# A change to a kernel

A Trainium2 kernel in raw Bass. Each change is traced through the code before it is run; then its result is given, and at the end why.

## The inputs

From the reference program:

~~~python
kernel_name = 'mk_xattn_ffn_d1_seqx_r8_a53ef8'
~~~

The reference program's inputs, by name, type and shape:

~~~text
x: float32 [16, 256, 128]
ctx_1024: float32 [16, 64, 128]
mask_BxS2_ik0: int32 [16, 64]
L0_xattn_Wq: float32 [128, 128]
L0_xattn_Wk: float32 [128, 128]
L0_xattn_Wv: float32 [128, 128]
L0_xattn_Wo: float32 [128, 128]
L0_ffn_gate_w: float32 [8, 128]
L0_ffn_wi_gate: float32 [8, 512, 128]
L0_ffn_wi_up: float32 [8, 512, 128]
L0_ffn_wo: float32 [8, 128, 512]
~~~

## The kernel

This version passes the check below. Parts that the changes do not touch are left out, as marked.

~~~python
from contextlib import ExitStack
import concourse.bass as bass
import numpy as np
from concourse import mybir
F32 = mybir.dt.float32
F32R = mybir.dt.float32r
BF16 = mybir.dt.bfloat16
I32 = mybir.dt.int32
U32 = mybir.dt.uint32
ALU = mybir.AluOpType
ACT = mybir.ActivationFunctionType
AX = mybir.AxisListType
P = 128
B, LQ, LK, D = 16, 256, 64, 128
HEADS, DPH = 16, 8
GROUPS, HG = 4, 4
TOKENS = B * LQ
TILES = TOKENS // P
E, F, TOPK = 8, 512, 2
CAP = int(TOKENS / E * 1.25)
ESLOTS = TOPK * CAP
SLOTS = E * ESLOTS
STILES = ESLOTS // P
ROW = 132
EPS = 1e-5
BIG = float(2.0 ** 127)
SCALE = DPH ** -0.5
ONE_ROW = 96
NROW = ONE_ROW + 1 + HEADS
FT = F // P
CHUNKS = [(0, 4), (4, 3), (7, 3)]
KBUF = 4
VROW = 2 * 144
BLOCKS = [(0, 3), (3, 4), (7, 3), (10, 2), (12, 1), (13, 1), (14, 1), (15, 1)]
ROUTED = {first + n + 2: m for m, (first, n) in enumerate(BLOCKS)}
POINTS = [(0,), (1,), (2,), (3,), (4,), (5,), (), (), (), (6, 7), (8, 9), (10, 11, 12, 13, 14, 15)]
DRAIN = [(), (0, 1, 2, 3, 4, 5), (), (), (6, 7, 8, 9, 10, 11, 12, 13, 14, 15), (), (), (), (), (), (), ()]
SENDS = {6: 2, 7: 2, 8: 1, 9: 1, 10: 3, 11: 3, 12: 2, 13: 3, 14: 3, 15: 3, 16: 3, 17: 2, 18: 2, 19: 2}
WARM = 36
PLACED = 16 * 4 * HG
C_IDENT = 0
C_KMASK = C_IDENT + P
C_VMASK = C_KMASK + GROUPS * HG
C_ORDER = C_VMASK + 2 * P
C_BASE = C_ORDER + E
C_LIMIT = C_BASE + TOPK * E
C_TRASH = C_LIMIT + TOPK
C_TOKEN = C_TRASH + TILES * TOPK
C_TRI = C_TOKEN + TILES
NCONST = C_TRI + P
# ... lines 51 to 76 left out
def program(nc, x, ctx, mask, wq, wk, wv, wo, gate, wgu, wdn, const, empty, zeros, out):
    slots = nc.dram_tensor("slots", [SLOTS + TOPK * TOKENS, ROW], F32, kind="Internal").ap()
    x_t = x.rearrange("(t p) d -> p t d", p=P)
    out_t = out[0:TOKENS, :].rearrange("(t p) d -> p t d", p=P)
    with ExitStack() as stack:
        def sb(name, shape, dt=F32, where=stack):
            return where.enter_context(nc.sbuf_tensor(name, shape, dt))
        def sem(name):
            return stack.enter_context(nc.semaphore(name))
        X = sb("X", [P, TILES, D])
        C = sb("C", [P, NCONST])
        W_RAW = [sb(f"w_raw{v}", [P, 2 * F + FT * D]) for v in range(2)]
        W_HI = [sb(f"w_hi{v}", [P, 2 * F], F32R) for v in range(2)]
        W_LO = [sb(f"w_lo{v}", [P, 2 * F], F32R) for v in range(2)]
        XL = [sb(f"xl{v}", [P, STILES, ROW]) for v in range(2)]
        IDX = [sb(f"idx{v}", [P, STILES], I32) for v in range(2)]
        part1 = ExitStack()
        def s1(name, shape, dt=F32):
            return sb(name, shape, dt, part1)
        TRI = s1("tri", [P, P], BF16)
        ONES = s1("ones", [P, P], BF16)
        CTX = s1("ctx", [P, B, LK])
        CTXM = s1("ctxm", [P, B, LK])
        CTX_HI = s1("ctx_hi", [P, B * LK], F32R)
        CTX_LO = s1("ctx_lo", [P, B * LK], F32R)
        MASKI = s1("maski", [P, B, LK], I32)
        MASKF = s1("maskf", [P, B, LK])
        ANY = s1("any", [P, B])
        NW = D + GROUPS * 96
        WQK = s1("wqk", [P, NW])
        WQK_HI = s1("wqk_hi", [P, NW], F32R)
        WQK_LO = s1("wqk_lo", [P, NW], F32R)
        SEL_HI = s1("sel_hi", [P, GROUPS, 3, 32], F32R)
        SEL_LO = s1("sel_lo", [P, GROUPS, 3, 32], F32R)
        WV = s1("wv", [P, D])
        WO = s1("wo", [P, D])
        GATE = s1("gate", [P, E])
        KC = s1("kc", [P, B, GROUPS, LK])
        V2 = s1("v2", [P, B, VROW])
        STATS = s1("stats", [P, TILES, 6])
        MV = s1("mv", [P, TILES, 2])
        VE = s1("ve", [P, TILES])
        RSTD = s1("rstd", [P, TILES])
        HALF = s1("half", [P, TILES])
        XN = [s1(f"xn{v}", [P, 2, D]) for v in range(2)]
        XT_HI = [s1(f"xt_hi{v}", [P, LQ], F32R) for v in range(2)]
        XT_LO = [s1(f"xt_lo{v}", [P, LQ], F32R) for v in range(2)]
        Q_HI = s1("q_hi", [P, LQ], F32R)
        Q_LO = s1("q_lo", [P, LQ], F32R)
        QS = [s1(f"qs{v}", [P, GROUPS, LQ], F32R) for v in range(2)]
        KS = s1("ks", [P, KBUF, GROUPS, HG * LK], F32R)
        MNEG = [s1(f"mneg{v}", [P, 2, 1 + HEADS]) for v in range(2)]
        PROBS = [s1(f"probs{v}", [P, GROUPS, 2, LQ]) for v in range(2)]
        LOGD = s1("logd", [P, LQ])
        GUESS = s1("guess", [P, LQ])
        ERR = s1("err", [P, LQ])
        RNEG = s1("rneg", [P, LQ])
        AT = s1("at", [P, LQ])
# ... lines 135 to 138 left out
        RALL = s1("rall", [P, TILES, ROW])
        X2T = [s1(f"x2t{v}", [P, LQ]) for v in range(2)]
        LOGIT = s1("logit", [P, TILES, E])
        R3 = s1("r3", [P, 8, TOPK * E])
        BEST = s1("best", [P, 8, 8])
        WHICH = s1("which", [P, 8, 8], U32)
        OH = s1("oh", [P, 8, TOPK, E], BF16)
        SEEN = s1("seen", [P, TOPK * E], BF16)
        ADDED = s1("added", [P, TOPK * E])
        DELTA = s1("delta", [P, 8])
        EXPD = s1("expd", [P, 8])
        DEN = s1("den", [P, 8])
        LIMIT = s1("limit", [P, 8, TOPK])
        PAST = s1("past", [P, 8, TOPK], I32)
        TRASH = s1("trash", [P, TILES, TOPK], I32)
        SLOT = s1("slot", [P, TILES, TOPK], I32)
        part1.close()
        part2 = ExitStack()
        def s2(name, shape, dt=F32):
            return sb(name, shape, dt, part2)
        EX_HI = [s2(f"ex_hi{v}", [P, ESLOTS], F32R) for v in range(2)]
        EX_LO = [s2(f"ex_lo{v}", [P, ESLOTS], F32R) for v in range(2)]
        SG = [s2(f"sg{v}", [P, 512]) for v in range(2)]
        H = [s2(f"h{v}", [P, FT, 512]) for v in range(2)]
        YS = [s2(f"ys{v}", [P, 4, D]) for v in range(2)]
        part2.close()
        BANK = [stack.enter_context(nc.psum_tensor(f"bank{i}", [P, 512], F32)) for i in range(8)]
        MX, ST, QP, DEN_PS, M0, M1 = BANK[0:2], BANK[2:4], BANK[4], BANK[5], BANK[6], BANK[7]
        OUT_PS = ST[1]
        K_PS = [MX[0], MX[1], QP, DEN_PS]
        GATE_PS, UP_PS, TB, Y_PS = BANK[0:2], BANK[2:4], BANK[4:6], BANK[6:8]
        const_in, mask_in, ctx_in, w_in = sem("const_in"), sem("mask_in"), sem("ctx_in"), sem("w_in")
# ... lines 171 to 173 left out
        raw_in = [sem(f"raw_in{v}") for v in range(2)]
# ... lines 175 to 198 left out
        w_hi_ready, w_ready = sem("w_hi_ready"), sem("w_ready")
        tb_full, ex_hi_ready, ex_ready, idx_ready = sem("tb_full"), sem("ex_hi_ready"), sem("ex_ready"), sem("idx_ready")
        g_full, u_full = sem("g_full"), sem("u_full")
        sg_ready, h_ready, dn_full, y_ready = sem("sg_ready"), sem("h_ready"), sem("dn_full"), sem("y_ready")
        returned = [sem(f"returned{v}") for v in range(2)]
        spare_in, stored = sem("spare_in"), sem("stored")
        IDENT = C[:, C_IDENT:C_IDENT + P]
        KMASK = C[:, C_KMASK:C_VMASK]
        VMASK = C[:, C_VMASK:C_ORDER].rearrange("p (s g c) -> p s g c", s=2, g=GROUPS)
        def over_batches(eng, step):
            for i in range(-1, B + 4):
                step(0, i)
        def ranks_of(m):
            return DEN_PS if BLOCKS[m][0] + BLOCKS[m][1] + 2 < B else MX[0]
        def has(it, off, ahead):
            return not isinstance(it, int) or 0 <= off + ahead < B
        def wait(eng, s, value):
            if not isinstance(value, int) or value > 0:
                eng.wait_ge(s, value)
        def held(eng, value):
            return value if isinstance(value, int) else eng.to_reg(value)
        def over_experts(eng, pair):
            pair(0, False)
            with eng.Fori(1, E // 2 - 1) as it:
                pair(it, False)
            pair(E // 2 - 1, True)
        RETURNS = [[sum(CHUNKS[m % 3][1] for m in range(n) if m % 2 == w) for w in range(2)] for n in range(7)]
        def first_rows(eng, c):
            t0, nt = CHUNKS[c]
            eng.dma_start(XL[0][:, t0:t0 + nt, :], slots[t0 * P:(t0 + nt) * P, :].rearrange("(t p) c -> p t c", p=P)).then_inc(xl_first[c], 16)
        def rows_loaded(eng, v, loads):
            if v == 0:
                wait(eng, xl_in[0], 16 * (loads - 1))
            else:
                eng.wait_ge(xl_in[1], 16 * loads)
        block = stack.enter_context(nc.Block())
        @block.sync
        def _(sp):
# ... lines 237 to 242 left out
            sp.dma_start(X[:, 0:8, :], x_t[:, 0:8, :]).then_inc(x_in[0], 16)
            sp.dma_start(C[:], const).then_inc(const_in, 16)
            sp.dma_start(WV[:], wv).then_inc(w_in, 16)
            for q in range(1, 4):
# ... lines 247 to 256 left out
            for v in range(2):
                sp.dma_start(W_RAW[v][:, 0:2 * F], wgu[v]).then_inc(raw_in[v], 16)
                sp.dma_start(W_RAW[v][:, 2 * F:], wdn[v]).then_inc(raw_in[v], 16)
            sp.wait_ge(k_used, 8)
            sp.wait_ge(ext_in, 64)
            def place_keys(j):
                b = slice(2 * j, 2 * j + 2)
                to = slice(2 * j % KBUF, 2 * j % KBUF + 2)
                done = keys_in[j % 2]
                sp.wait_ge(st_full, 4 * (2 * j - 2))
                for part in range(4):
                    for h in range(HG):
                        rows = slice(32 * part + DPH * h, 32 * part + DPH * h + DPH) if part < 3 else slice(ONE_ROW, ONE_ROW + 1)
                        sp.dma_start(KS[rows, to, :, h * LK:(h + 1) * LK].bitcast(F32), KC[rows, b, :, :]).then_inc(done, 16)
            def store_sums(i):
                sp.wait_ge(x1_ready, i + 1)
                sp.dma_start(out_t[:, 2 * i:2 * i + 2, :], X[:, 2 * i:2 * i + 2, :]).then_inc(stored, 16)
# ... lines 274 to 284 left out
            def pair(it, last):
                for v in range(2):
                    if last:
                        continue
                    sp.wait_ge(y_ready, 6 * it + 3 * v + 3)
                    e = 2 * it + (v + 2)
                    sp.dma_start(W_RAW[v][:, 0:2 * F], wgu[bass.ds(e, 1)].rearrange("a p f -> (a p) f")).then_inc(raw_in[v], 16)
                    sp.dma_start(W_RAW[v][:, 2 * F:], wdn[bass.ds(e, 1)].rearrange("a p f -> (a p) f")).then_inc(raw_in[v], 16)
                    sp.dma_start(XL[v][:], slots[bass.ds(e * ESLOTS, ESLOTS), :].rearrange("(t p) c -> p t c", p=P)
                                 ).then_inc(xl_in[v], 16)
            over_experts(sp, pair)
            sp.wait_ge(stored, 16 * B)
            sp.wait_ge(spare_in, 16)
            for w in range(2):
                sp.wait_ge(returned[w], 16 * 10 * (E // 2))
        @block.gpsimd
        def _(pool):
            nc.gpsimd.memset(KC[ONE_ROW:, :, :, :], 1.0).then_inc(pool_setup, 1)
            for v in range(2):
                ins = nc.gpsimd.memset(QS[v][ONE_ROW:ONE_ROW + 1, :, :].bitcast(F32), 1.0)
            ins.then_inc(pool_setup, 1)
            pool.wait_ge(pool_setup, 2)
            nc.gpsimd.memset(HALF[:], -0.5)
            nc.gpsimd.memset(ONES[:], 1.0)
            for v in range(2):
                nc.gpsimd.memset(MNEG[v][:], 1.0)
            nc.gpsimd.memset(RALL[:, :, D:ROW], 0.0)
            nc.gpsimd.memset(V2[:], 0.0).then_inc(v2_clear, 1)
            nc.gpsimd.memset(SEL_HI[:, :, 1, :].bitcast(F32), 0.0)
            nc.gpsimd.memset(SEL_LO[:].bitcast(F32), 0.0).then_inc(pool_setup, 1)
            pool.wait_ge(pool_setup, 3)
            pool.wait_ge(const_in, 16)
            ident_g = IDENT.rearrange("p (g c) -> p g c", g=GROUPS)
            for part, sel in ((0, SEL_HI), (2, SEL_HI), (1, SEL_LO)):
                ins = nc.gpsimd.tensor_copy(sel[:, :, part, :], ident_g)
            ins.then_inc(pool_setup, 1)
            nc.gpsimd.tensor_copy(TRI[:], C[:, C_TRI:C_TRI + P])
            nc.gpsimd.tensor_copy(SEEN[:], C[:, C_BASE:C_LIMIT])
            nc.gpsimd.tensor_copy(TRASH[:].rearrange("p t k -> p (t k)"), C[:, C_TRASH:C_TOKEN])
            nc.gpsimd.tensor_copy(RALL[:, :, D + 2], C[:, C_TOKEN:C_TOKEN + TILES]).then_inc(pool_setup, 1)
            def inverse_deviation(part, tiles):
                pool.wait_ge(ve_ready, part)
                nc.gpsimd.tensor_tensor(RSTD[:, tiles], VE[:, tiles], HALF[:, tiles], ALU.pow).then_inc(rstd_ready, 1)
            inverse_deviation(1, slice(0, 8))
            pool.wait_ge(const_in, 16)
            pool.wait_ge(k_used, 8)
            pool.wait_ge(ext_in, 64)
            def spread_keys(i):
                nc.gpsimd.tensor_tensor(
                    KS[0:NROW, i].rearrange("p g (h k) -> p g h k", h=HG),
                    KC[0:NROW, i].unsqueeze(2).to_broadcast([NROW, GROUPS, HG, LK]),
                    KMASK[0:NROW].rearrange("p (g h) -> p g h", g=GROUPS).unsqueeze(3).to_broadcast([NROW, GROUPS, HG, LK]),
                    ALU.mult).then_inc(ks_ready, 1)
            def inverse_deviation2(it, off):
                i, u = 2 * it + off, off % 2
                wait(pool, ve2_ready, i - 1)
                nc.gpsimd.tensor_tensor(RSTD2[u][:], VE2[u][:], HALF[:, 0:2], ALU.pow).then_inc(rstd2_ready, 1)
            def milestone(off, n):
                if off >= B:
                    return
                if n == 2:
                    pool.wait_ge(m_ready, 4 * off + 3)
                elif n == 3:
                    pool.wait_ge(at_ready, off)
                elif n == 4:
                    pool.wait_ge(x1_ready, off)
                elif n == 5 and off + 1 < B:
                    pool.wait_ge(m_ready, 4 * off + 5)
            def send(tile, off, n):
                for k in range(TOPK):
                    milestone(off, n + k)
                    nc.gpsimd.indirect_dma_start(
                        out=slots[:, :], out_offset=bass.IndirectOffsetOnAxis(ap=SLOT[:, tile, k:k + 1], axis=0),
                        in_=RALL[:, tile, :], in_offset=None).then_inc(sent[k], 16)
            def step(it, off):
                if has(it, off, -2):
# ... lines 361 to 367 left out
                for tile in range(first, first + SENDS.get(off, 0)):
                    if tile == 0:
                        pool.wait_ge(filled, 16 * E)
                    for m, (b0, n) in enumerate(BLOCKS):
                        if tile == 2 * b0:
                            pool.wait_ge(slot_ready, m + 1)
                    send(tile, off, TOPK * (tile - first))
            over_batches(pool, step)
            def split_weights(e, v, loads):
                loaded, used = held(pool, 32 * loads), held(pool, 12 * e - 12)
                pool.wait_ge(const_in, 16)
                pool.wait_ge(raw_in[v], loaded)
                wait(pool, u_full, used)
                nc.gpsimd.tensor_copy(W_HI[v][:], W_RAW[v][:, 0:2 * F]).then_inc(w_hi_ready, 1)
                pool.wait_ge(w_hi_ready, e + 1)
                nc.gpsimd.tensor_tensor(W_LO[v][:], W_RAW[v][:, 0:2 * F], W_HI[v][:].bitcast(F32), ALU.subtract
                                        ).then_inc(w_ready, 1)
            def pair(it, last):
                for v in range(2):
                    if not (last and v == 1) and not (isinstance(it, int) and it == 0 and v == 0):
                        split_weights(2 * it + (v + 1), 1 - v, it + (v + 1))
                    for w in range(2):
                        wait(pool, returned[w], 160 * it + 16 * RETURNS[3 * v][w])
                    for c, (t0, nt) in enumerate(CHUNKS):
                        n = 3 * v + c
                        rows = held(pool, 6 * it + (n + 1))
                        pool.wait_ge(stored, 16 * B)
                        pool.wait_ge(y_ready, rows)
                        for t in range(nt):
                            j = t0 + t
                            nc.gpsimd.indirect_dma_start(
                                out=out[:, :],
                                out_offset=bass.IndirectOffsetOnAxis(ap=IDX[v][:, j:j + 1], axis=0),
                                in_=YS[n % 2][:, t, :], in_offset=None, compute_op=ALU.add).then_inc(returned[n % 2], 16)
            pool.wait_ge(spare_in, 16)
            over_experts(pool, pair)
        @block.scalar
        def _(act):
            nc.scalar.preload_act_table_set("natural_log_exp_and_others")
            act.wait_ge(wqk_in, 32)
            nc.scalar.copy(WQK_HI[:], WQK[:]).then_inc(wsplit, 1)
            act.wait_ge(setup, 3)
            nc.scalar.copy(CTX_HI[:], CTXM[:].rearrange("p b k -> p (b k)")).then_inc(ctx_split, 1)
            for n in range(8):
                g, half = n // 2, n % 2
                act.wait_ge(k_full, n + 1)
                nc.scalar.copy(KC[0:96, 8 * half:8 * half + 8, g, :].bitcast(F32R),
                               K_PS[n % 4][0:96, :].rearrange("p (b k) -> p b k", k=LK)).then_inc(k_hi, 1)
            def exps(it, off, c, j):
                i = 2 * it + (off + c)
                act.wait_ge(st_full, 4 * i + (j + 1))
                if j == 0:
                    wait(act, pv_full, i - 1)
                nc.scalar.activation(PROBS[(off + c) % 2][:, j].rearrange("p s q -> p (s q)"), ST[j % 2][:], ACT.Exp
                                     ).then_inc(p_ready, 1)
            def weights_of(m):
                tiles = 2 * BLOCKS[m][1]
                act.wait_ge(delta_ready, m + 1)
                nc.scalar.activation(EXPD[:, 0:tiles], DELTA[:, 0:tiles], ACT.Exp).then_inc(expd_ready, 1)
            def keep_values(n):
                act.wait_ge(v_full, n + 1)
                act.wait_ge(v2_clear, 1)
                for half in range(2):
                    rows = slice(LK * half, LK * half + LK)
                    to = V2[rows, 4 * n:4 * n + 4].rearrange("p b (s x) -> p b s x", s=2)[:, :, :, DPH * half:DPH * half + D]
                    ins = nc.scalar.copy(to.rearrange("p b s (g c) -> p b s g c", g=GROUPS)[:, :, :, :, 0:DPH],
                                         ST[n % 2][rows, :].rearrange("p (b g s f e) -> p b s g f e", b=4, g=GROUPS, s=2, f=2)[:, :, :, :, half, :])
                ins.then_inc(v_used, 1)
            def stack_queries(it, off, h):
                i, u = 2 * it + off, off % 2
                act.wait_ge(sel_full, 2 * i + (3 + h))
                if h == 0:
                    wait(act, st_full, 4 * i)
                nc.scalar.copy(QS[1 - u][0:96, 2 * h:2 * h + 2, :].rearrange("p g q -> p (g q)"), QP[0:96, :]).then_inc(qs_ready, 1)
            def step(it, off):
# ... lines 443 to 466 left out
                if has(it, off, -2):
                    act.wait_ge(tx2_full, i - 1)
                    nc.scalar.copy(X2T[u][:], M1[:, 0:LQ]).then_inc(x2t_ready, 1)
                if has(it, off, -1):
                    act.wait_ge(logd_ready, i)
                    nc.scalar.activation(GUESS[:], LOGD[:], ACT.Exp, scale=-1.0).then_inc(guess_ready, 1)
                if has(it, off, 1):
# ... lines 474 to 476 left out
                if has(it, off, 0):
                    act.wait_ge(mt_full, i + 1)
                    nc.scalar.copy(QS[u][ONE_ROW:NROW, :, :],
                                   M0[0:1 + HEADS, 0:LQ].unsqueeze(1).to_broadcast([1 + HEADS, GROUPS, LQ])).then_inc(aug_ready, 1)
# ... lines 481 to 485 left out
                if off in (B + 1, B + 2):
                    v = off - B - 1
                    act.wait_ge(raw_in[v], 32)
                    nc.scalar.copy(W_HI[v][:], W_RAW[v][:, 0:2 * F]).then_inc(w_hi_ready, 1)
            over_batches(act, step)
            nc.scalar.preload_act_table_set("silu_and_others")
            for v in range(2):
                act.wait_ge(sent[v], 16 * TOPK * TILES // 2)
            first_rows(act, 1)
            def slots_hi(tn, v, chunks=(0, 1, 2)):
                for c in chunks:
                    t0, nt = CHUNKS[c]
                    act.wait_ge(tb_full, tn + (c + 1))
                    nc.scalar.copy(EX_HI[v][:, t0 * P:(t0 + nt) * P], TB[(3 * v + c) % 2][:, 0:nt * P]).then_inc(ex_hi_ready, 1)
            slots_hi(0, 0, (0, 1))
            def pair(it, last):
                for v in range(2):
                    for c, (t0, nt) in enumerate(CHUNKS):
                        for f in range(FT):
                            m = 12 * v + 4 * c + f
                            act.wait_ge(g_full, 24 * it + (m + 1))
                            wait(act, h_ready, 24 * it + (m - 1))
                            nc.scalar.activation(SG[m % 2][:, 0:nt * P], GATE_PS[m % 2][:, 0:nt * P], ACT.Silu).then_inc(sg_ready, 1)
                        if isinstance(it, int) and it == 0 and v == 0 and c == 0:
                            slots_hi(0, 0, (2,))
                    if not (last and v == 1):
                        slots_hi(6 * it + (3 * v + 3), 1 - v)
            over_experts(act, pair)
        @block.tensor
        def _(pe):
            def product3(ps, hi, lo, m_hi, m_lo):
                nc.tensor.matmul(ps, hi, m_hi, start=True, stop=False)
                nc.tensor.matmul(ps, lo, m_hi, start=False, stop=False)
                return nc.tensor.matmul(ps, hi, m_lo, start=False, stop=True)
# ... lines 520 to 546 left out
            def scores(it, off, c, j):
                i, u = 2 * it + (off + c), (off + c) % 2
                if j == 0:
                    pe.wait_ge(aug_ready, i + 1)
                wait(pe, p_ready, 4 * i + (j - 1))
                if isinstance(it, int) and i == 0 and j < 2:
                    pe.wait_ge(v_used, 4)
                for s in range(2):
                    mm = nc.tensor.matmul(ST[j % 2][:, s * LQ:(s + 1) * LQ], KS[0:NROW, i % KBUF, j, s * P:(s + 1) * P],
                                          QS[u][0:NROW, j, :], start=True, stop=True)
                mm.then_inc(st_full, 1)
            def select(it, off, h):
                i = 2 * it + off
                if h == 0:
                    pe.wait_ge(qlo_ready, i + 2)
                wait(pe, qs_ready, 2 * i + (2 + h))
                for gg in range(2):
                    g = 2 * h + gg
                    ps = QP[0:96, gg * LQ:(gg + 1) * LQ]
                    nc.tensor.matmul(ps, SEL_HI[:, g].rearrange("p a c -> p (a c)"), Q_HI[:], start=True, stop=False)
                    mm = nc.tensor.matmul(ps, SEL_LO[:, g].rearrange("p a c -> p (a c)"), Q_LO[:], start=False, stop=True)
                mm.then_inc(sel_full, 1)
            def project_values(n):
                pe.wait_ge(w_in, 48)
                if n >= 2:
                    pe.wait_ge(v_used, n - 1)
                for b in range(4):
                    for copy in range(2):
                        mm = nc.tensor.matmul(ST[n % 2][copy * LK:(copy + 1) * LK, b * D:(b + 1) * D], CTX[:, 4 * n + b, :], WV[:],
                                              start=True, stop=True)
                mm.then_inc(v_full, 1)
            def values(it, off, what):
                i, v = off, (off + 1) % 2
                for s in range(2):
                    for g in range(GROUPS):
                        w = V2[:, i - 1, s * D + 32 * g:s * D + 32 * g + 32] if what == 0 else VMASK[:, s, g, :]
                        mm = nc.tensor.matmul((OUT_PS, DEN_PS)[what][32 * g:32 * g + 32, 0:LQ], w,
                                              PROBS[v][:, g, s, :], start=(s == 0), stop=(s == 1))
                return mm
# ... lines 586 to 597 left out
            def step(it, off):
# ... lines 599 to 646 left out
                if has(it, off, 0):
                    pe.wait_ge(m_ready, 4 * i + 4)
                    for t in range(2):
                        mm = nc.tensor.transpose(M0[0:1 + HEADS, t * P:(t + 1) * P], MNEG[u][:, t, :], IDENT)
                    mm.then_inc(mt_full, 1)
                if has(it, off, -2):
                    pe.wait_ge(x2t_ready, i - 1)
                    for t in range(2):
                        mm = nc.tensor.matmul(M1[:, t * E:(t + 1) * E], X2T[u][:, t * P:(t + 1) * P], GATE[:], start=True, stop=True)
                    mm.then_inc(lg_full, 1)
                if has(it, off, 1):
                    select(it, off, 1)
                if has(it, off, -1):
# ... lines 660 to 662 left out
                    for t in range(2):
                        mm = nc.tensor.matmul(M1[:, t * D:(t + 1) * D], AT[:, t * P:(t + 1) * P], WO[:], start=True, stop=True)
                    mm.then_inc(wo_full, 1)
                if off in ROUTED and off < B:
                    rank(ROUTED[off])
# ... lines 668 to 671 left out
            def turn_slots(tn, loads, v, chunks):
                if loads is not None:
                    rows_loaded(pe, v, loads)
                for c in chunks:
                    t0, nt = CHUNKS[c]
                    if loads is None:
                        pe.wait_ge(xl_first[c], 16)
                    wait(pe, ex_ready, tn + (c - 1))
                    for t in range(nt):
                        mm = nc.tensor.transpose(TB[(3 * v + c) % 2][:, t * P:(t + 1) * P], XL[v][:, t0 + t, 0:D], IDENT)
                    mm.then_inc(tb_full, 1)
            def down(it, n, v, nt):
                pe.wait_ge(h_ready, 24 * it + 4 * (n + 1))
                if n >= 2 or not isinstance(it, int):
                    wait(pe, y_ready, 6 * it + (n - 1))
                for t in range(nt):
                    for f in range(FT):
                        mm = nc.tensor.matmul(Y_PS[n % 2][:, t * D:(t + 1) * D], H[n % 2][:, f, t * P:(t + 1) * P],
                                              W_RAW[v][:, 2 * F + f * D:2 * F + (f + 1) * D], start=(f == 0), stop=(f == FT - 1))
                mm.then_inc(dn_full, 1)
            pe.wait_ge(w_hi_ready, 1)
            for n in range(WARM):
                nc.tensor.matmul(GATE_PS[1][:], W_HI[0][:, 0:P], W_HI[0][:, 0:512], start=True, stop=True)
            turn_slots(0, None, 0, (0, 1))
            def pair(it, last):
                for v in range(2):
                    pe.wait_ge(w_ready, 2 * it + (v + 1))
                    for c, (t0, nt) in enumerate(CHUNKS):
                        n = 3 * v + c
                        pe.wait_ge(ex_ready, 6 * it + (n + 1))
                        cols = slice(t0 * P, (t0 + nt) * P)
                        for f in range(FT):
                            m = 4 * n + f
                            for ps, w0, read, full in ((GATE_PS, 0, sg_ready, g_full), (UP_PS, F, h_ready, u_full)):
                                wait(pe, read, 24 * it + (m - 1))
                                w = slice(w0 + f * P, w0 + (f + 1) * P)
                                mm = product3(ps[m % 2][:, 0:nt * P], W_HI[v][:, w], W_LO[v][:, w], EX_HI[v][:, cols], EX_LO[v][:, cols])
                                mm.then_inc(full, 1)
                            if f == 1 and c > 0:
                                down(it, n - 1, v, CHUNKS[c - 1][1])
                        if isinstance(it, int) and it == 0 and v == 0 and c == 0:
                            turn_slots(0, None, 0, (2,))
                    if not (last and v == 1):
                        turn_slots(6 * it + (3 * v + 3), it + (v + 1), 1 - v, (0, 1))
                    down(it, 3 * v + 2, v, CHUNKS[2][1])
                    if not (last and v == 1):
                        turn_slots(6 * it + (3 * v + 3), it + (v + 1), 1 - v, (2,))
            over_experts(pe, pair)
        @block.vector
        def _(dve):
# ... lines 722 to 727 left out
            any_b = ANY[:].unsqueeze(2).to_broadcast([P, B, LK])
            nc.vector.tensor_tensor(CTXM[:], CTX[:], any_b, ALU.mult).then_inc(setup, 1)
            dve.wait_ge(wsplit, 1)
            nc.vector.tensor_tensor(WQK_LO[:], WQK[:], WQK_HI[:].bitcast(F32), ALU.subtract).then_inc(wsplit, 1)
            dve.wait_ge(ctx_split, 1)
            nc.vector.tensor_tensor(CTX_LO[:], CTXM[:].rearrange("p b k -> p (b k)"), CTX_HI[:].bitcast(F32), ALU.subtract
                                    ).then_inc(ctx_split, 1)
            nc.vector.tensor_scalar(MASKF[:], MASKF[:], -1.0, BIG, ALU.add, ALU.mult).then_inc(setup, 1)
            dve.wait_ge(setup, 4)
            nc.vector.tensor_tensor(MASKF[:], MASKF[:], any_b, ALU.mult).then_inc(setup, 1)
            def statistics(first, last):
                for t in range(first, last):
                    if t % 8 == 0:
                        dve.wait_ge(x_in[t // 8], 16)
                    ins = nc.vector.bn_stats(STATS[:, t, :], X[:, t, :])
                return ins
            def mean_and_variance(first, last, steps):
                dve.wait_ge(setup, steps)
                for t in range(first, last):
                    ins = nc.vector.bn_aggr(MV[:, t, :], STATS[:, t, :])
                ins.then_inc(setup, 1)
                dve.wait_ge(setup, steps + 1)
                nc.vector.tensor_scalar(VE[:, first:last], MV[:, first:last, 1], EPS, None, ALU.add).then_inc(ve_ready, 1)
# ... lines 751 to 758 left out
            def norm(i, v):
                dve.wait_ge(rstd_ready, i // 4 + 1 if isinstance(i, int) else 4)
                wait(dve, tx_full, i - 1)
                xv, mv, rstd = X[:, bass.ds(2 * i, 2), :], MV[:, bass.ds(2 * i, 2), :], RSTD[:, bass.ds(2 * i, 2)]
                for t in range(2):
                    ins = nc.vector.tensor_scalar(XN[v][:, t, :], xv[:, t, :], mv[:, t, 0:1], rstd[:, t:t + 1], ALU.subtract, ALU.mult)
                ins.then_inc(xn_ready, 1)
            norm(0, 0)
            def row_max(it, off, m):
                i, u = 2 * it + off, off % 2
                t, b = m // 2, m % 2
                dve.wait_ge(mx_full, 4 * i + (m + 1))
                if m == 0:
                    wait(dve, mt_full, i - 1)
                nc.vector.tensor_reduce(MNEG[u][:, t, 1 + 8 * b:9 + 8 * b], MX[b][:].rearrange("p (h k) -> p h k", k=LK),
                                        AX.X, ALU.max, negate=True).then_inc(m_ready, 1)
            def link(m, done):
                dve.wait_ge(route_step, ROUTE * m + done)
            ROUTE = 10
# ... lines 778 to 834 left out
            def routing(i, point):
                if i not in ROUTED:
                    return
                for part in (POINTS if i < B else DRAIN)[point]:
                    if part < 6:
                        choose(ROUTED[i], part)
                    else:
                        place(ROUTED[i], part - 6)
            def step(it, off):
# ... lines 844 to 911 left out
                if has(it, off, -1):
                    dve.wait_ge(wo_full, i)
                    xv = X[:, bass.ds(2 * i - 2, 2), :]
                    nc.vector.tensor_tensor(xv, M1[:, 0:2 * D].rearrange("p (t d) -> p t d", t=2), xv, ALU.add).then_inc(x1_ready, 1)
                if has(it, off, -1):
                    there = held(dve, i)
                    dve.wait_ge(x_in[3], 16)
                    dve.wait_ge(x1_ready, there)
                    for t in range(2):
                        ins = nc.vector.bn_stats(STATS2[1 - u][:, t, :], xv[:, t, :])
                    ins.then_inc(ln2_step, 1)
                routing(i, 11)
                if isinstance(it, int) and -1 <= off < 2:
# ... lines 925 to 927 left out
            over_batches(dve, step)
            def slots_lo(tn, v, chunks=(0, 1, 2)):
                for c in chunks:
                    t0, nt = CHUNKS[c]
                    cols = slice(t0 * P, (t0 + nt) * P)
                    dve.wait_ge(ex_hi_ready, tn + (c + 1))
                    nc.vector.tensor_tensor(EX_LO[v][:, cols], TB[(3 * v + c) % 2][:, 0:nt * P], EX_HI[v][:, cols].bitcast(F32),
                                            ALU.subtract).then_inc(ex_ready, 1)
            def tokens_of(v, loads):
                if loads is None:
                    for c in range(3):
                        dve.wait_ge(xl_first[c], 16)
                else:
                    rows_loaded(dve, v, loads)
                nc.vector.tensor_copy(IDX[v][:], XL[v][:, :, D + 2]).then_inc(idx_ready, 1)
            def weigh(it, n, v):
                t0, nt = CHUNKS[n % 3]
                dve.wait_ge(dn_full, 6 * it + (n + 1))
                wait(dve, returned[n % 2], 160 * it + 16 * RETURNS[n][n % 2])
                for t in range(nt):
                    k = (t0 + t) * P // CAP
                    ins = nc.vector.tensor_scalar(YS[n % 2][:, t, :], Y_PS[n % 2][:, t * D:(t + 1) * D],
                                                  XL[v][:, t0 + t, D + k:D + k + 1], None, ALU.mult)
                ins.then_inc(y_ready, 1)
            slots_lo(0, 0, (0, 1))
            def pair(it, last):
                for v in range(2):
                    for c, (t0, nt) in enumerate(CHUNKS):
                        n = 3 * v + c
                        for f in range(FT):
                            m = 4 * n + f
                            dve.wait_ge(sg_ready, 24 * it + (m + 1))
                            dve.wait_ge(u_full, 24 * it + (m + 1))
                            if f == 0:
                                wait(dve, dn_full, 6 * it + (n - 1))
                            nc.vector.tensor_tensor(H[n % 2][:, f, 0:nt * P], SG[m % 2][:, 0:nt * P], UP_PS[m % 2][:, 0:nt * P],
                                                    ALU.mult).then_inc(h_ready, 1)
                            if f == 2 and c > 0:
                                weigh(it, n - 1, v)
                        if isinstance(it, int) and it == 0 and v == 0 and c == 0:
                            slots_lo(0, 0, (2,))
                            tokens_of(0, None)
                    if not (last and v == 1):
                        slots_lo(6 * it + (3 * v + 3), 1 - v)
                    weigh(it, 3 * v + 2, v)
                    if not (last and v == 1):
                        for w in range(2):
                            wait(dve, returned[w], 160 * it + 16 * RETURNS[3 * v][w])
                        tokens_of(1 - v, it + (v + 1))
            over_experts(dve, pair)
def kernel(**inputs):
    import concourse.bacc as bacc
    from concourse.bass_utils import run_bass_kernel_spmd
    a = {k: np.asarray(v) for k, v in inputs.items()}
    const, empty, zeros = constants()
    def stacked(w):
        g = w.reshape(D, GROUPS, 1, 32)
        return np.ascontiguousarray(np.broadcast_to(g, (D, GROUPS, 3, 32)).reshape(D, GROUPS * 96))
    wg, wu, wd = (a["L0_ffn_" + n] for n in ("wi_gate", "wi_up", "wo"))
    arrays = {
        "x": np.ascontiguousarray(a["x"].reshape(TOKENS, D)),
        "ctx": np.ascontiguousarray(a["ctx_1024"].transpose(2, 0, 1)),
        "mask": np.ascontiguousarray(a["mask_BxS2_ik0"]),
        "wq": a["L0_xattn_Wq"],
        "wk": stacked(a["L0_xattn_Wk"]),
        "wv": a["L0_xattn_Wv"],
        "wo": a["L0_xattn_Wo"],
        "gate": np.ascontiguousarray(a["L0_ffn_gate_w"].T),
        "wgu": np.ascontiguousarray(np.concatenate([wg.transpose(0, 2, 1), wu.transpose(0, 2, 1)], axis=2)),
        "wdn": np.ascontiguousarray(wd.transpose(0, 2, 1).reshape(E, FT, P, D).transpose(0, 2, 1, 3).reshape(E, P, FT * D)),
        "const": const,
        "empty": empty,
        "zeros": zeros,
    }
    nc = bacc.Bacc("TRN2", target_bir_lowering=False, num_devices=1)
    args = [nc.dram_tensor(f"in_{n}", v.shape, mybir.dt.from_np(v.dtype), kind="ExternalInput").ap() for n, v in arrays.items()]
    args.append(nc.dram_tensor("out", (TOKENS + ESLOTS, D), F32, kind="ExternalOutput").ap())
    program(nc, *args)
    r = run_bass_kernel_spmd(nc, [{f"in_{n}": v for n, v in arrays.items()}], core_ids=[0])
    return r.results[0]["out"][0:TOKENS].reshape(B, LQ, D)
~~~

## The check

Each version is built for the chip and then run in the instruction-level simulator with its race detector on. The run must end, and the outputs must be finite and agree with the reference within bounds. A version can fail by a data race, a semaphore race, a deadlock, NaN or inf, wrong values, a read of memory that it has not written, or a refusal by the build. The simulator fills memory that was never written with NaN and refuses most reads of bytes that still belong to an earlier tile.

## Change 1, to the kernel above

~~~diff
--- before.py
+++ after.py
@@ -28,7 +28,9 @@
 ONE_ROW = 96
 NROW = ONE_ROW + 1 + HEADS
 FT = F // P
-CHUNKS = [(0, 4), (4, 3), (7, 3)]
+LOADS = [(0, 2), (2, 4), (6, 4)]
+LOADS_BACK = [(8, 2), (4, 4), (0, 4)]
+NC = STILES // 2
 KBUF = 4
 VROW = 2 * 144
 BLOCKS = [(0, 3), (3, 4), (7, 3), (10, 2), (12, 1), (13, 1), (14, 1), (15, 1)]
@@ -158,9 +160,9 @@
             return sb(name, shape, dt, part2)
         EX_HI = [s2(f"ex_hi{v}", [P, ESLOTS], F32R) for v in range(2)]
         EX_LO = [s2(f"ex_lo{v}", [P, ESLOTS], F32R) for v in range(2)]
-        SG = [s2(f"sg{v}", [P, 512]) for v in range(2)]
-        H = [s2(f"h{v}", [P, FT, 512]) for v in range(2)]
-        YS = [s2(f"ys{v}", [P, 4, D]) for v in range(2)]
+        SG = [s2(f"sg{v}", [P, 2 * P]) for v in range(2)]
+        H = [s2(f"h{v}", [P, FT, 2 * P]) for v in range(2)]
+        YS = [s2(f"ys{c}", [P, 2, D]) for c in range(NC)]
         part2.close()
         BANK = [stack.enter_context(nc.psum_tensor(f"bank{i}", [P, 512], F32)) for i in range(8)]
         MX, ST, QP, DEN_PS, M0, M1 = BANK[0:2], BANK[2:4], BANK[4], BANK[5], BANK[6], BANK[7]
@@ -200,7 +202,7 @@
         tb_full, ex_hi_ready, ex_ready, idx_ready = sem("tb_full"), sem("ex_hi_ready"), sem("ex_ready"), sem("idx_ready")
         g_full, u_full = sem("g_full"), sem("u_full")
         sg_ready, h_ready, dn_full, y_ready = sem("sg_ready"), sem("h_ready"), sem("dn_full"), sem("y_ready")
-        returned = [sem(f"returned{v}") for v in range(2)]
+        returned = [sem(f"returned{c}") for c in range(NC)]
         spare_in, stored = sem("spare_in"), sem("stored")
         IDENT = C[:, C_IDENT:C_IDENT + P]
         KMASK = C[:, C_KMASK:C_VMASK]
@@ -222,9 +224,14 @@
             with eng.Fori(1, E // 2 - 1) as it:
                 pair(it, False)
             pair(E // 2 - 1, True)
-        RETURNS = [[sum(CHUNKS[m % 3][1] for m in range(n) if m % 2 == w) for w in range(2)] for n in range(7)]
+        def loads_of(v):
+            return LOADS_BACK if v else LOADS
+        def tile_of(v, c):
+            return STILES - 2 * c - 2 if v else 2 * c
+        def turned(c):
+            return 1 if c == 0 else 2 if c < 3 else 3
         def first_rows(eng, c):
-            t0, nt = CHUNKS[c]
+            t0, nt = LOADS[c]
             eng.dma_start(XL[0][:, t0:t0 + nt, :], slots[t0 * P:(t0 + nt) * P, :].rearrange("(t p) c -> p t c", p=P)).then_inc(xl_first[c], 16)
         def rows_loaded(eng, v, loads):
             if v == 0:
@@ -286,7 +293,7 @@
                 for v in range(2):
                     if last:
                         continue
-                    sp.wait_ge(y_ready, 6 * it + 3 * v + 3)
+                    sp.wait_ge(y_ready, 2 * NC * it + NC * v + NC)
                     e = 2 * it + (v + 2)
                     sp.dma_start(W_RAW[v][:, 0:2 * F], wgu[bass.ds(e, 1)].rearrange("a p f -> (a p) f")).then_inc(raw_in[v], 16)
                     sp.dma_start(W_RAW[v][:, 2 * F:], wdn[bass.ds(e, 1)].rearrange("a p f -> (a p) f")).then_inc(raw_in[v], 16)
@@ -295,8 +302,8 @@
             over_experts(sp, pair)
             sp.wait_ge(stored, 16 * B)
             sp.wait_ge(spare_in, 16)
-            for w in range(2):
-                sp.wait_ge(returned[w], 16 * 10 * (E // 2))
+            for c in range(NC):
+                sp.wait_ge(returned[c], 32 * E)
         @block.gpsimd
         def _(pool):
             nc.gpsimd.memset(KC[ONE_ROW:, :, :, :], 1.0).then_inc(pool_setup, 1)
@@ -373,32 +380,24 @@
                             pool.wait_ge(slot_ready, m + 1)
                     send(tile, off, TOPK * (tile - first))
             over_batches(pool, step)
-            def split_weights(e, v, loads):
-                loaded, used = held(pool, 32 * loads), held(pool, 12 * e - 12)
-                pool.wait_ge(const_in, 16)
-                pool.wait_ge(raw_in[v], loaded)
-                wait(pool, u_full, used)
-                nc.gpsimd.tensor_copy(W_HI[v][:], W_RAW[v][:, 0:2 * F]).then_inc(w_hi_ready, 1)
-                pool.wait_ge(w_hi_ready, e + 1)
-                nc.gpsimd.tensor_tensor(W_LO[v][:], W_RAW[v][:, 0:2 * F], W_HI[v][:].bitcast(F32), ALU.subtract
-                                        ).then_inc(w_ready, 1)
             def pair(it, last):
                 for v in range(2):
-                    if not (last and v == 1) and not (isinstance(it, int) and it == 0 and v == 0):
-                        split_weights(2 * it + (v + 1), 1 - v, it + (v + 1))
-                    for w in range(2):
-                        wait(pool, returned[w], 160 * it + 16 * RETURNS[3 * v][w])
-                    for c, (t0, nt) in enumerate(CHUNKS):
-                        n = 3 * v + c
-                        rows = held(pool, 6 * it + (n + 1))
+                    for c in range(NC):
+                        if c == 0:
+                            for w in range(3):
+                                wait(pool, returned[w], 64 * it + 32 * v)
+                        if c == 2:
+                            for w in range(3, NC):
+                                wait(pool, returned[w], 64 * it + 32 * v)
+                        rows = held(pool, 2 * NC * it + (NC * v + c + 1))
                         pool.wait_ge(stored, 16 * B)
                         pool.wait_ge(y_ready, rows)
-                        for t in range(nt):
-                            j = t0 + t
+                        for t in range(2):
+                            j = tile_of(v, c) + t
                             nc.gpsimd.indirect_dma_start(
                                 out=out[:, :],
                                 out_offset=bass.IndirectOffsetOnAxis(ap=IDX[v][:, j:j + 1], axis=0),
-                                in_=YS[n % 2][:, t, :], in_offset=None, compute_op=ALU.add).then_inc(returned[n % 2], 16)
+                                in_=YS[c][:, t, :], in_offset=None, compute_op=ALU.add).then_inc(returned[c], 16)
             pool.wait_ge(spare_in, 16)
             over_experts(pool, pair)
         @block.scalar
@@ -494,18 +493,27 @@
             first_rows(act, 1)
             def slots_hi(tn, v, chunks=(0, 1, 2)):
                 for c in chunks:
-                    t0, nt = CHUNKS[c]
+                    t0, nt = loads_of(v)[c]
                     act.wait_ge(tb_full, tn + (c + 1))
                     nc.scalar.copy(EX_HI[v][:, t0 * P:(t0 + nt) * P], TB[(3 * v + c) % 2][:, 0:nt * P]).then_inc(ex_hi_ready, 1)
             slots_hi(0, 0, (0, 1))
+            def weights_hi(v, part, loads):
+                cols = slice(F // 2 * part, F // 2 * part + F // 2)
+                loaded = held(act, 32 * loads)
+                act.wait_ge(raw_in[v], loaded)
+                nc.scalar.copy(W_HI[v][:, cols], W_RAW[v][:, cols]).then_inc(w_hi_ready, 1)
             def pair(it, last):
                 for v in range(2):
-                    for c, (t0, nt) in enumerate(CHUNKS):
+                    split = not (last and v == 1) and not (isinstance(it, int) and it == 0 and v == 0)
+                    for c in range(NC):
                         for f in range(FT):
-                            m = 12 * v + 4 * c + f
-                            act.wait_ge(g_full, 24 * it + (m + 1))
-                            wait(act, h_ready, 24 * it + (m - 1))
-                            nc.scalar.activation(SG[m % 2][:, 0:nt * P], GATE_PS[m % 2][:, 0:nt * P], ACT.Silu).then_inc(sg_ready, 1)
+                            n = NC * v + c
+                            m = FT * n + f
+                            act.wait_ge(g_full, 2 * NC * FT * it + (m + 1))
+                            wait(act, h_ready, 2 * NC * FT * it + (m - 1))
+                            nc.scalar.activation(SG[m % 2][:], GATE_PS[m % 2][:, 0:2 * P], ACT.Silu).then_inc(sg_ready, 1)
+                            if split and c in (2, 3) and f in (1, 2):
+                                weights_hi(1 - v, 2 * (c - 2) + f - 1, it + (v + 1))
                         if isinstance(it, int) and it == 0 and v == 0 and c == 0:
                             slots_hi(0, 0, (2,))
                     if not (last and v == 1):
@@ -673,18 +681,18 @@
                 if loads is not None:
                     rows_loaded(pe, v, loads)
                 for c in chunks:
-                    t0, nt = CHUNKS[c]
+                    t0, nt = loads_of(v)[c]
                     if loads is None:
                         pe.wait_ge(xl_first[c], 16)
                     wait(pe, ex_ready, tn + (c - 1))
                     for t in range(nt):
                         mm = nc.tensor.transpose(TB[(3 * v + c) % 2][:, t * P:(t + 1) * P], XL[v][:, t0 + t, 0:D], IDENT)
                     mm.then_inc(tb_full, 1)
-            def down(it, n, v, nt):
-                pe.wait_ge(h_ready, 24 * it + 4 * (n + 1))
+            def down(it, n, v):
+                pe.wait_ge(h_ready, 2 * NC * FT * it + FT * (n + 1))
                 if n >= 2 or not isinstance(it, int):
-                    wait(pe, y_ready, 6 * it + (n - 1))
-                for t in range(nt):
+                    wait(pe, y_ready, 2 * NC * it + (n - 1))
+                for t in range(2):
                     for f in range(FT):
                         mm = nc.tensor.matmul(Y_PS[n % 2][:, t * D:(t + 1) * D], H[n % 2][:, f, t * P:(t + 1) * P],
                                               W_RAW[v][:, 2 * F + f * D:2 * F + (f + 1) * D], start=(f == 0), stop=(f == FT - 1))
@@ -696,24 +704,24 @@
             def pair(it, last):
                 for v in range(2):
                     pe.wait_ge(w_ready, 2 * it + (v + 1))
-                    for c, (t0, nt) in enumerate(CHUNKS):
-                        n = 3 * v + c
-                        pe.wait_ge(ex_ready, 6 * it + (n + 1))
-                        cols = slice(t0 * P, (t0 + nt) * P)
+                    for c in range(NC):
+                        n = NC * v + c
+                        pe.wait_ge(ex_ready, 6 * it + (3 * v + turned(c)))
+                        cols = slice(tile_of(v, c) * P, (tile_of(v, c) + 2) * P)
                         for f in range(FT):
-                            m = 4 * n + f
+                            m = FT * n + f
                             for ps, w0, read, full in ((GATE_PS, 0, sg_ready, g_full), (UP_PS, F, h_ready, u_full)):
-                                wait(pe, read, 24 * it + (m - 1))
+                                wait(pe, read, 2 * NC * FT * it + (m - 1))
                                 w = slice(w0 + f * P, w0 + (f + 1) * P)
-                                mm = product3(ps[m % 2][:, 0:nt * P], W_HI[v][:, w], W_LO[v][:, w], EX_HI[v][:, cols], EX_LO[v][:, cols])
+                                mm = product3(ps[m % 2][:, 0:2 * P], W_HI[v][:, w], W_LO[v][:, w], EX_HI[v][:, cols], EX_LO[v][:, cols])
                                 mm.then_inc(full, 1)
                             if f == 1 and c > 0:
-                                down(it, n - 1, v, CHUNKS[c - 1][1])
+                                down(it, n - 1, v)
                         if isinstance(it, int) and it == 0 and v == 0 and c == 0:
                             turn_slots(0, None, 0, (2,))
                     if not (last and v == 1):
                         turn_slots(6 * it + (3 * v + 3), it + (v + 1), 1 - v, (0, 1))
-                    down(it, 3 * v + 2, v, CHUNKS[2][1])
+                    down(it, NC * v + NC - 1, v)
                     if not (last and v == 1):
                         turn_slots(6 * it + (3 * v + 3), it + (v + 1), 1 - v, (2,))
             over_experts(pe, pair)
@@ -928,7 +936,7 @@
             over_batches(dve, step)
             def slots_lo(tn, v, chunks=(0, 1, 2)):
                 for c in chunks:
-                    t0, nt = CHUNKS[c]
+                    t0, nt = loads_of(v)[c]
                     cols = slice(t0 * P, (t0 + nt) * P)
                     dve.wait_ge(ex_hi_ready, tn + (c + 1))
                     nc.vector.tensor_tensor(EX_LO[v][:, cols], TB[(3 * v + c) % 2][:, 0:nt * P], EX_HI[v][:, cols].bitcast(F32),
@@ -941,27 +949,37 @@
                     rows_loaded(dve, v, loads)
                 nc.vector.tensor_copy(IDX[v][:], XL[v][:, :, D + 2]).then_inc(idx_ready, 1)
             def weigh(it, n, v):
-                t0, nt = CHUNKS[n % 3]
-                dve.wait_ge(dn_full, 6 * it + (n + 1))
-                wait(dve, returned[n % 2], 160 * it + 16 * RETURNS[n][n % 2])
-                for t in range(nt):
+                c, t0 = n % NC, tile_of(v, n % NC)
+                dve.wait_ge(dn_full, 2 * NC * it + (n + 1))
+                wait(dve, returned[c], 64 * it + 32 * v)
+                for t in range(2):
                     k = (t0 + t) * P // CAP
-                    ins = nc.vector.tensor_scalar(YS[n % 2][:, t, :], Y_PS[n % 2][:, t * D:(t + 1) * D],
+                    ins = nc.vector.tensor_scalar(YS[c][:, t, :], Y_PS[n % 2][:, t * D:(t + 1) * D],
                                                   XL[v][:, t0 + t, D + k:D + k + 1], None, ALU.mult)
                 ins.then_inc(y_ready, 1)
             slots_lo(0, 0, (0, 1))
+            def weights_lo(v, part, e):
+                cols = slice(F // 2 * part, F // 2 * part + F // 2)
+                split = held(dve, 4 * e - 5 + part)
+                dve.wait_ge(w_hi_ready, split)
+                ins = nc.vector.tensor_tensor(W_LO[v][:, cols], W_RAW[v][:, cols], W_HI[v][:, cols].bitcast(F32), ALU.subtract)
+                if part == 3:
+                    ins.then_inc(w_ready, 1)
             def pair(it, last):
                 for v in range(2):
-                    for c, (t0, nt) in enumerate(CHUNKS):
-                        n = 3 * v + c
+                    split = not (last and v == 1) and not (isinstance(it, int) and it == 0 and v == 0)
+                    for c in range(NC):
+                        n = NC * v + c
                         for f in range(FT):
-                            m = 4 * n + f
-                            dve.wait_ge(sg_ready, 24 * it + (m + 1))
-                            dve.wait_ge(u_full, 24 * it + (m + 1))
+                            m = FT * n + f
+                            dve.wait_ge(sg_ready, 2 * NC * FT * it + (m + 1))
+                            dve.wait_ge(u_full, 2 * NC * FT * it + (m + 1))
                             if f == 0:
-                                wait(dve, dn_full, 6 * it + (n - 1))
-                            nc.vector.tensor_tensor(H[n % 2][:, f, 0:nt * P], SG[m % 2][:, 0:nt * P], UP_PS[m % 2][:, 0:nt * P],
-                                                    ALU.mult).then_inc(h_ready, 1)
+                                wait(dve, dn_full, 2 * NC * it + (n - 1))
+                            nc.vector.tensor_tensor(H[n % 2][:, f, :], SG[m % 2][:], UP_PS[m % 2][:, 0:2 * P], ALU.mult).then_inc(h_ready, 1)
+                            if f == 1 and split and c >= 3:
+                                weights_lo(1 - v, 2 * c - 6, 2 * it + (v + 1))
+                                weights_lo(1 - v, 2 * c - 5, 2 * it + (v + 1))
                             if f == 2 and c > 0:
                                 weigh(it, n - 1, v)
                         if isinstance(it, int) and it == 0 and v == 0 and c == 0:
@@ -969,10 +987,10 @@
                             tokens_of(0, None)
                     if not (last and v == 1):
                         slots_lo(6 * it + (3 * v + 3), 1 - v)
-                    weigh(it, 3 * v + 2, v)
+                    weigh(it, NC * v + NC - 1, v)
                     if not (last and v == 1):
-                        for w in range(2):
-                            wait(dve, returned[w], 160 * it + 16 * RETURNS[3 * v][w])
+                        for c in range(NC):
+                            wait(dve, returned[c], 64 * it + 32 * v)
                         tokens_of(1 - v, it + (v + 1))
             over_experts(dve, pair)
 def kernel(**inputs):
~~~

### Trace

1. Hunks in order.
- Constants: `CHUNKS` becomes `LOADS`, `LOADS_BACK`, `NC = STILES // 2`. CAP = 640, ESLOTS = 1280, STILES = 10, so NC = 5.
- Part 2 tiles: SG and H halve to 256 columns; YS becomes five tiles of [P, 2, 128].
- `returned`: five semaphores, one per chunk.
- Helpers `loads_of`, `tile_of`, `turned`; `first_rows` uses LOADS.
- Sync: new `y_ready` thresholds and final waits.
- Pool: `split_weights` is removed; scatters go two tiles per chunk with a split wait.
- Scalar: new counts, and `weights_hi` in four parts.
- Tensor: new counts, `turned(c)`, two-tile chunks.
- Vector: new counts, `weights_lo`, per-chunk `weigh`.

2. Do chunks cover the loaded columns? For v = 0, `tile_of` gives 0, 2, 4, 6, 8; the loads end at tiles 2, 6, 10; `turned` gives 1, 2, 2, 3, 3. For v = 1 it gives 8, 6, 4, 2, 0, with loads (8,2), (4,4), (0,4), and again 1, 2, 2, 3, 3 suffices. The largest transpose group is 4 tiles, 512 fp32 columns, one bank. Each expert still adds three to `tb_full`, `ex_hi_ready` and `ex_ready`, so `6 * it + 3 * v` stands.

3. Start-up order. PE turns loads 0 and 1, runs chunk 0 on `ex_ready` 1, then turns load 2 after `ex_ready` 1 (TB[0] reused). Scalar and Vector serve load 2 after their chunk 0, and PE needs it only at chunk 3. At an expert's end PE turns loads 0 and 1, runs the last `down`, then turns load 2. That `down` at n = 4 waits `y_ready` 3, while Vector has already weighed chunk 3 (count 4). No cycle here.

4. PSUM and ring counts. Per pair there are 10 chunks and 40 f steps, both even, so parity holds across trips. GATE_PS[m%2] waits `sg_ready` m-1, UP_PS waits `h_ready` m-1, and SG waits `h_ready` m-1. H[n%2] at f = 0 waits `dn_full` n-1, meaning `down` n-2 finished. Y_PS waits `y_ready` n-1, meaning n-2 was weighed. Each is the exact predecessor in its two-slot ring, for pair 0, a middle pair (it = 1 adds 40 and 10) and the last, save that the first two `down` calls of the last pair, where `it` is an int, wait for no `y_ready` and follow the earlier `weigh` calls through their `h_ready` wait.

5. Weight split, high part. Parts come from (c, f) = (2,1), (2,2), (3,1), (3,2): 0, 1, 2, 3, each 256 columns, covering 1024. Pool formerly had `wait(pool, u_full, used)` before overwriting W_HI. Is that lost? Scalar has just waited `g_full` for a chunk of the current expert. The Trainium skill's TensorE page says matmuls start and complete in program order, so the previous expert's reads of W_HI[1-v] are finished. Vector has waited `u_full` as well before writing W_LO[1-v].

6. Counts of `w_hi_ready`. Experts 0 and 1 give one each in `step`. Expert e ≥ 2 starts at 2 + 4(e-2) = 4e-6, so part p is complete at 4e-5+p, which is `split = held(dve, 4 * e - 5 + part)`. For e = 2, parts 0 to 3 wait 3, 4, 5, 6; for e = 7 the last wait is 26 = 2 + 24. All late increments come from Scalar in order. `w_ready` grows by one on part 3; the other parts precede it on Vector's strict FIFO. The first two experts' W_LO writes lie in left-out lines.

7. Can the split deadlock? Vector at c = 3, f = 1 needs parts 0 and 1, which Scalar issues at c = 2. At c = 4 it needs parts 2 and 3, issued at c = 3. Scalar needs `raw_in[1-v]`: it = 0, v = 1 asks 64 on buffer 0, whose second load Sync issues after `y_ready` 5, all before Vector enters v = 1. For it = 1, v = 0, buffer 1 needs 64 after `y_ready` 10. No cycle. That `y_ready` also follows every `down` read of W_RAW[v] and the earlier split reads.

8. YS and IDX reuse. Each expert adds two scatters, 32, to each `returned[c]`; before expert 2it+v the total is 64it+32v. `weigh` waits exactly that before writing YS[c], and a new scatter cannot start before this `weigh` has incremented `y_ready`, so different increments cannot meet the wait. Before `tokens_of(1 - v, ...)` Vector waits the same values, covering expert e-1, last user of IDX[1-v]. Final 32 * 8 = 256 equals `32 * E`.

9. Aliasing of part 2 over part 1. EX takes bytes 0 to 20480, SG to 22528, H to 30720, YS to 35840, if packed without padding. YS now lies over WQK_LO, SEL, WV, WO, GATE and the head of KC. PE reads of these precede its down products in program order, and YS is written only after `dn_full`. KC's readers feed keys that scores consumed earlier. Part 2's space falls by 9 KiB.

10. Scatter order, the riskiest. Formerly all scatters of an expert returned before the next expert's. Now chunks 0 and 1 wait only `returned[0..2]`; chunk 2 waits the other two. The DMA page of the Trainium skill warns that an accumulate beside another access of the same bytes can lose a write. Do rows coincide? After v = 0 the outstanding tiles are 6 to 9; v = 1 opens with 8, 9, 6, 7. All are in 5 to 9, where `k = (t0 + t) * P // CAP` is 1. After v = 1 the outstanding tiles are 2, 3, 0, 1 and v = 0 opens with 0 to 3, all k = 0. A token has one expert per choice, so token rows are disjoint. Tiles 4 and 5 come at chunk 2, after all returns.

11. Unused slots remain. `out` has only ESLOTS spare rows, so experts share spare rows, and tile 9 of expert e may name a row that tile 9 of e+1 names. `constants` is left out, so the rows are not known. If zero rows lie there, the adds are of zero into rows that `[0:TOKENS]` discards, so values would not change. Whether the detector would count such a pair stays open: a possible data race, not a certain one.

12. Operand legality. `weights_hi` reads and writes SBUF on Scalar; `weights_lo` has both SBUF inputs starting at partition 0, the same quadrant. Product3 at 256 columns stays within a bank. `k` in `weigh` is taken per tile, so chunk (4, 5) straddles CAP correctly.

13. Weighing. Every printed count closes; the riskiest new access is the overlapping accumulate, closed for real tokens by `tile_of` reversing v = 1 and by the `c == 2` wait. The only residue is step 11's spare rows, which would be a data race if they fail. The forecast is a pass, with that doubt.

Verdict before the run: it passes the check (chance of passing: 66 in 100).

### Result

The version failed with a data race.

~~~text
RaceCondition: Single-core race (core 0)
READ(out) without proper synchronization with prior op WRITE(out) that updates returned4 to 32, but this READ only waited on returned4 >= 0. Both are SDMA packets (numbered per (queue, engine) ring, over the whole run, in the order their producers registered them): prior is packet #73 on SWDGE queue 0 (qPoolDynamic) engine 0; current is packet #75 on SWDGE queue 0 (qPoolDynamic) engine 0: same ring (engine 0), but no packet from #73 up to (not including) #75 carries DMB, and a bit on the later packet itself orders nothing before it. Remedy: DMB on the earlier packet (or one between them) if th [cut]
Prior Instruction I-630 :  PL DMACopy out=[dt.float32@out_set:[[128, 5376], [1, 128]]] in=[dt.float32@ys4_set+128:[[256, 128], [1, 128]], dt.int32@idx0_set+9:[[10, 128], [1, 1]], R[Pool_last_index_628]] queue=qPoolDynamic mode=Copy oob_is_err=True cce_op=AluOpType.add single_packet=False ant_dge_precooked=False  update:S[returned4]+=16
Current Instruction I-641 :  PL DMACopy out=[dt.float32@out_set:[[128, 5376], [1, 128]]] in=[dt.float32@ys0_set+128:[[256, 128], [1, 128]], dt.int32@idx1_set+9:[[10, 128], [1, 1]], R[Pool_last_index_639]] queue=qPoolDynamic mode=Copy oob_is_err=True cce_op=AluOpType.add single_packet=False ant_dge_precooked=False  update:S[returned0]+=16
~~~

## Trying a fix

Step 11 named it: I-630 adds `idx0` tile 9 from `ys4`; I-641 adds `idx1` tile 9 from `ys0` with `returned4` unwaited. Unused slots likely name spare rows by position. Each tile needs its predecessor returned; reordering v = 1 preserves overlap.

~~~diff
--- before.py
+++ after.py
@@ -30,5 +30,5 @@
 FT = F // P
 LOADS = [(0, 2), (2, 4), (6, 4)]
-LOADS_BACK = [(8, 2), (4, 4), (0, 4)]
+LOADS_BACK = [(6, 4), (4, 2), (0, 4)]
 NC = STILES // 2
 KBUF = 4
@@ -228,5 +228,5 @@
             return LOADS_BACK if v else LOADS
         def tile_of(v, c):
-            return STILES - 2 * c - 2 if v else 2 * c
+            return (6, 8, 4, 0, 2)[c] if v else 2 * c
         def turned(c):
             return 1 if c == 0 else 2 if c < 3 else 3
@@ -385,8 +385,8 @@
                     for c in range(NC):
                         if c == 0:
-                            for w in range(3):
+                            for w in range(4):
                                 wait(pool, returned[w], 64 * it + 32 * v)
-                        if c == 2:
-                            for w in range(3, NC):
+                        if c == 1:
+                            for w in range(4, NC):
                                 wait(pool, returned[w], 64 * it + 32 * v)
                         rows = held(pool, 2 * NC * it + (NC * v + c + 1))
~~~

Chunk 0 now meets only the previous expert's chunk 4: tiles 6, 7 against 8, 9, or 0, 1 against 2, 3, always of one choice. Chunk 1 follows `returned[4]`. `turned` still covers the new loads, whose sizes 4, 2, 4 fit a bank, and all counts and space stay. The risk is that spare rows do not go by position, or that a later fault was hidden. A pass is likely. Chance of passing: 85 in 100.

The patched version passed the check.

The run confirms that the new order of tiles and waits satisfies the race detector; it was not run on a chip. The patch cures the fault for the check. Position-named spare rows remain a guess at the left-out `constants`. It gives up the overlap with the previous expert's chunk 3 and that of its chunk 4 past chunk 0. Awaiting all five `returned` semaphores at `c == 0` would also order the pair.

## Why change 1 failed

The deciding rule is from the DMA page of the Trainium skill: an accumulate waits for the semaphore of an earlier DMA on the same bytes, and one ring does not order its read after the earlier write. The original kernel awaited both `returned` semaphores before each expert. A chip could lose such an add too, but the shared rows likely lie at or above `TOKENS`, which `out[0:TOKENS]` discards.

On a chip. Only the checker objects to this; by the code and the pages no harm to the result on a chip follows (not run).

The trace in hindsight. Step 11 reached the place, then let it go: "Whether the detector would count such a pair stays open". The check lists a data race as a failure in itself, and step 10 had already cited the DMA page's warning, which makes no exception for rows nobody reads.

The printed code showed enough to suspect the pair, though `constants`, which gives the rows, is left out: `ESLOTS` spare rows for `E` experts, and no wait on `returned[4]` before chunk 0. Step 10 showed only that token rows are disjoint. Step 13 claimed no more than "for real tokens"; its false step was to forecast a pass with the spare rows left open. The reversal that step 10 credits also brought the same slot positions of neighbouring experts together.

The counts and offsets of steps 2 to 8 hold on recount. The patched version keeps an overlap between experts, of chunk 4 with the next chunk 0, but on different slot positions.

To carry over. When a change lets accumulating scatters of neighbouring experts overlap, compare all rows they may name, the shared spare rows of unused slots included: an unordered pair fails a race check even if the row is discarded.
